# A change to a kernel

A Trainium2 kernel in raw Bass for eight cores. Each change is traced through the code before it is run; then its result is given, and at the end why.

## The inputs

From the reference program:

~~~python
kernel_name = 'mk_xattn_seq_d2_seqx_r8_c4b142'
~~~

The reference program's inputs, by name, type and shape, before any split over the cores:

~~~text
x: float32 [16, 256, 128]
ctx_768: float32 [16, 64, 96]
L0_xattn_pre_w1: float32 [96, 128]
L0_xattn_pre_w2: float32 [128, 128]
L0_xattn_norm_w: float32 [4, 128]
L0_xattn_in_proj_w: float32 [4, 512, 128]
L0_xattn_conv_w: float32 [4, 256, 4]
L0_xattn_conv_b: float32 [4, 256]
L0_xattn_x_proj_w: float32 [4, 40, 256]
L0_xattn_dt_proj_w: float32 [4, 256, 8]
L0_xattn_dt_proj_b: float32 [4, 256]
L0_xattn_A_log: float32 [4, 256, 16]
L0_xattn_D_param: float32 [4, 256]
L0_xattn_out_proj_w: float32 [4, 128, 256]
L0_xattn_final_norm_w: float32 [128]
L1_xattn_Wq1: float32 [128, 1024]
L1_xattn_Wk1: float32 [128, 1024]
L1_xattn_Wv1: float32 [128, 1024]
L1_xattn_Wo1: float32 [1024, 128]
L1_xattn_bo1: float32 [128]
L1_xattn_Wq2: float32 [128, 1024]
L1_xattn_Wk2: float32 [96, 1024]
L1_xattn_Wv2: float32 [96, 1024]
L1_xattn_Wo2: float32 [1024, 128]
L1_xattn_bo2: float32 [128]
L1_xattn_Wp: float32 [128, 1024]
L1_xattn_bp: float32 [1024]
L1_xattn_Wf: float32 [512, 128]
L1_xattn_bf: float32 [128]
L1_xattn_g1: float32 [128]
L1_xattn_b1: float32 [128]
L1_xattn_g2: float32 [128]
L1_xattn_b2: float32 [128]
L1_xattn_g3: float32 [128]
L1_xattn_b3: float32 [128]
~~~

## The kernel

This version passes the check below. Parts that the changes do not touch are left out, as marked.

~~~python
import concourse.bass as bass
from concourse import mybir
from contextlib import ExitStack
fp32 = mybir.dt.float32
ALU = mybir.AluOpType
ACT = mybir.ActivationFunctionType
AX = mybir.AxisListType
CORES = 8
P = 128
B = 16 // CORES
S = 256
SC = 64
T = S + SC
CD = 96
L = 4
DI = 256
NH = DI // P
NS = 16
DC = 4
DR = 8
EPS = 1e-5
BANK = 512
SIZES = [3, 3, 3, 3, 3, 1]
NG = len(SIZES)
STARTS = [sum(SIZES[:g]) for g in range(NG)]
PIECES = [(h, STARTS[g], n) for h in range(NH) for g, n in enumerate(SIZES)]
NP = len(PIECES)
STEPS = L * B
RING = 6
HRING = 8
PRING = 2
POOL_PIECES = (2, 4, 10)
DVE_PIECES = tuple(i for i in range(NP) if i not in POOL_PIECES)
NPOOL, NDVE = len(POOL_PIECES), len(DVE_PIECES)
BC = 2 * NS
XPW = BC + DR
DTROW = BC
U_RMS, U_XI, U_XP, U_Z, U_DT = 0, 1, 3, (4, 5), 6
NU = 8
CH_NORM, CH_BIAS, CH_D, NCH = 0, 1, 1 + NH, 1 + 2 * NH
def mamba_phase(nc, H, X, XN, vec, eye, ones, ctxT, dram):
    ctx = ExitStack()
    with ctx:
        def sb(name, shape, dt=fp32):
            return ctx.enter_context(nc.sbuf_tensor(name, shape, dt))
        def sem(name):
            return ctx.enter_context(nc.semaphore(name))
        eps, nil = sb("eps", [P, 1]), sb("nil", [P, max(SIZES), 1])
        ip = sb("ip", [P, L, 2 * DI])
        cw = sb("cw", [P, L, DC, DI])
        Wxp = sb("Wxp", [P, L, NH, XPW])
        Wdt = sb("Wdt", [P, L, DI])
        Wop = sb("Wop", [P, L, NH, P])
        ch = sb("ch", [P, L, NCH])
        A = sb("A", [P, L * NH * NS])
        dg = sb("dg", [P, 2, NH, P])
        sq = sb("sq", [P, T])
        rs = sb("rs", [P, T])
        xn = sb("xn", [P, T + DC - 1])
        F = sb("F", [P, T])
        u = sb("u", [P, 2, NH, T])
        sz = sb("sz", [P, 2, NH, T])
        dt = sb("dt", [P, 2, NH, T])
        dtu = sb("dtu", [P, 2, NH, T])
        Bb = sb("Bb", [P, NS, T])
        Cb = sb("Cb", [P, 2, NS, T])
        dA = sb("dA", [P, RING, max(SIZES), T])
        dB = sb("dB", [P, PRING, max(SIZES), T])
        hs = sb("hs", [P, HRING, max(SIZES), T])
        yg = sb("yg", [P, NH, T])
        w1, w2, pre = hs[0:CD, HRING - 1, 0, 0:P], hs[:, HRING - 1, 1, 0:P], hs[:, HRING - 1, 2, 0:B * SC]
        psB = [ctx.enter_context(nc.psum_tensor(f"psB{i}", [P, 2 * BANK], fp32)) for i in range(2)]
        psY = ctx.enter_context(nc.psum_tensor("psY", [P, BANK], fp32))
        psV = ctx.enter_context(nc.psum_tensor("psV", [P, BANK], fp32))
        psP = [ctx.enter_context(nc.psum_tensor(f"psP{i}", [P, BANK], fp32)) for i in range(2)]
        pre_in, x_in, small_in, eye_in = sem("pre_in"), sem("x_in"), sem("small_in"), sem("eye_in")
        front_in = [sem(f"front_in{l}") for l in range(L)]
        proj_in = [sem(f"proj_in{l}") for l in range(L)]
        later_in = sem("later_in")
        rows_stored = sem("rows_stored")
        b_in = [sem(f"b_in{g}") for g in range(NG)]
        c_in = [[sem(f"c_in{par}_{g}") for g in range(NG)] for par in range(2)]
        consts_set, zero_set, idle_set = sem("consts_set"), sem("zero_set"), sem("idle_set")
        pre_mm, pre_act = sem("pre_mm"), sem("pre_act")
        folded, a_exp, a_ready = sem("folded"), sem("a_exp"), sem("a_ready")
        h_updated, sq_ready, rstd_ready, xn_ready = sem("h_updated"), sem("sq_ready"), sem("rstd_ready"), sem("xn_ready")
        proj_done, proj_evac = sem("proj_done"), sem("proj_evac")
        dtu_ready, v_ready = sem("dtu_ready"), sem("v_ready")
        drive_done, pdrive_done = sem("drive_done"), sem("pdrive_done")
        dA_ready, pdA_ready, scan_done = sem("dA_ready"), sem("pdA_ready"), sem("scan_done")
        dg_set, z_done, reduce_done, g_ready = sem("dg_set"), sem("z_done"), sem("reduce_done"), sem("g_ready")
        out_done = sem("out_done")
        fin_sq, fin_sum, fin_ln, fin_rs = sem("fin_sq"), sem("fin_sum"), sem("fin_ln"), sem("fin_rs")
        fin_x, fin_xc, fin_scaled = sem("fin_x"), sem("fin_xc"), sem("fin_scaled")
        block = ctx.enter_context(nc.Block())
        def first_needed(U):
            return SC if U // B == L - 1 else 0
        def seq(U):
            return H[:, U % B, :]
        def drives(U, i):
            return U * NDVE + DVE_PIECES.index(i) + 1
        def pdrives(U, i):
            return U * NPOOL + POOL_PIECES.index(i) + 1
        def flat(t, n):
            return t[:, 0:n * T].rearrange("p (n t) -> p n t", t=T)
        fb = (STEPS - 2) % B
        fsq, frs, fxc, fsum = sq[:, 0:S], rs[:, 0:S], xn[:, 0:S], psP[1][:, 0:S]
        @block.sync
        def _(sp):
            for dst, src in ((w1, dram["pre_w1"]), (ctxT[:], dram["ctxT"]), (w2, dram["pre_w2"])):
                sp.dma_start(dst, src).then_inc(pre_in, 16)
            sp.dma_start(H[:, :, SC:T], dram["xT"]).then_inc(x_in, 16)
            for dst, src in ((ones[:], dram["ones"]), (ch[:], dram["ch"]), (A[:], dram["al"])):
                sp.dma_start(dst, src).then_inc(small_in, 16)
            def front_weights(l):
                for dst, src in ((ip[:, l], dram["ip"][l]), (cw[:, l], dram["cw"](l))):
                    sp.dma_start(dst, src).then_inc(front_in[l], 16)
            def proj_weights(l):
                for dst, src in ((Wxp[:, l], dram["xp"][l]), (Wdt[DTROW:DTROW + DR + 1, l], dram["dtw"][l]),
                                 (Wop[:, l], dram["op"][l])):
                    sp.dma_start(dst, src).then_inc(proj_in[l], 16)
            def spread(f):
                t0 = first_needed(f)
                sp.wait_ge(proj_evac, f * NU + U_XP + 1)
                sp.dma_start(dram["bc"][f], F[0:BC, :]).then_inc(rows_stored, 16)
                sp.wait_ge(rows_stored, 16 * (f + 1))
                def b_rows(g):
                    n0, n = STARTS[g], SIZES[g]
                    if f >= 1:
                        if NG + g in POOL_PIECES:
                            sp.wait_ge(pdrive_done, pdrives(f - 1, NG + g))
                        else:
                            sp.wait_ge(drive_done, drives(f - 1, NG + g))
                    sp.dma_start(Bb[:, n0:n0 + n, :],
                                 dram["bc"][f:f + 1, n0:n0 + n, :].broadcast_to([P, n, T])).then_inc(b_in[g], 16)
                def c_rows(g):
                    n0, n = STARTS[g], SIZES[g]
                    if f >= 2:
                        sp.wait_ge(z_done, (f - 2) * NP + NG + g + 1)
                    sp.dma_start(Cb[:, f % 2, n0:n0 + n, t0:],
                                 dram["bc"][f:f + 1, NS + n0:NS + n0 + n, t0:].broadcast_to([P, n, T - t0])
                                 ).then_inc(c_in[f % 2][g], 16)
                for g in range(4):
                    b_rows(g)
                c_rows(0)
                b_rows(4)
                b_rows(5)
                for g in range(1, NG):
                    c_rows(g)
            front_weights(0)
            proj_weights(0)
            sp.dma_start(eye[:], dram["eye"]).then_inc(eye_in, 16)
            front_weights(1)
            front_weights(2)
            for f in range(STEPS):
                spread(f)
                if f + 1 < L:
                    if f + 1 > 2:
                        front_weights(f + 1)
                    proj_weights(f + 1)
                elif f + 1 == L:
                    for dst, src in dram["later"]:
                        sp.dma_start(dst, src).then_inc(later_in, 16)
            sp.wait_ge(later_in, 16 * len(dram["later"]))
        @block.gpsimd
        def _(pool):
            nc.gpsimd.memset(eps[:], EPS)
            nc.gpsimd.memset(nil[:], 0.0)
            nc.gpsimd.memset(xn[:, 0:DC - 1], 0.0).then_inc(consts_set, 1)
            def times_u(f, h):
                pool.wait_ge(proj_evac, f * NU + U_DT + h + 1)
                if f >= 2:
                    pool.wait_ge(v_ready, (f - 2) * NH + h + 1)
                nc.gpsimd.tensor_tensor(dtu[:, f % 2, h], dt[:, f % 2, h], u[:, f % 2, h],
                                        ALU.mult).then_inc(dtu_ready, 1)
            def drive(U, i):
                h, n0, n = PIECES[i]
                k = pdrives(U, i) - 1
                pool.wait_ge(b_in[i % NG], 16 * (U + 1))
                pool.wait_ge(dtu_ready, U * NH + h + 1)
                if k >= PRING:
                    before = (k - PRING) // NPOOL * NP + POOL_PIECES[(k - PRING) % NPOOL]
                    pool.wait_ge(scan_done, before + 1)
                nc.gpsimd.tensor_tensor(dB[:, k % PRING, 0:n], Bb[:, n0:n0 + n, :],
                                        dtu[:, U % 2, h:h + 1, :].broadcast_to([P, n, T]),
                                        ALU.mult).then_inc(pdrive_done, 1)
            def times_c(U, i):
                h, n0, n = PIECES[i]
                t0 = first_needed(U)
                if h == 0:
                    pool.wait_ge(c_in[U % 2][i], 16 * (U // 2 + 1))
                pool.wait_ge(scan_done, U * NP + i + 1)
                r = (U * NP + i) % HRING
                nc.gpsimd.tensor_tensor(hs[:, r, 0:n, t0:], hs[:, r, 0:n, t0:], Cb[:, U % 2, n0:n0 + n, t0:],
                                        ALU.mult).then_inc(z_done, 1)
            def fold(l):
                pool.wait_ge(front_in[l], 16 * 2)
                nc.gpsimd.tensor_tensor(cw[:, l], ip[:, l, 0:DI].unsqueeze(1).broadcast_to([P, DC, DI]), cw[:, l],
                                        ALU.mult).then_inc(folded, 1)
            def skip_weights(l):
                if l >= 2:
                    pool.wait_ge(reduce_done, (l - 1) * B * NP)
                nc.gpsimd.tensor_tensor(dg[:, l % 2], eye[:].unsqueeze(1).broadcast_to([P, NH, P]),
                                        ch[:, l, CH_D:CH_D + NH].unsqueeze(2).broadcast_to([P, NH, P]),
                                        ALU.mult).then_inc(dg_set, 1)
            pool.wait_ge(folded, 1)
            fold(1)
            for h in range(NH):
                times_u(0, h)
            fold(2)
            pool.wait_ge(small_in, 16 * 3)
            pool.wait_ge(eye_in, 16)
            skip_weights(0)
            skip_weights(1)
            for U in range(STEPS):
                f = U + 1
                drive(U, 2)
                if U > 0:
                    times_u(U, 1)
                times_c(U, 0)
                drive(U, 4)
                for i in range(1, 7):
                    times_c(U, i)
                if U % B == 0 and 2 <= U // B + 1 < L:
                    if U // B + 1 > 2:
                        fold(U // B + 1)
                    skip_weights(U // B + 1)
                times_c(U, 7)
                drive(U, 10)
                if f < STEPS:
                    times_u(f, 0)
                times_c(U, 8)
                times_c(U, 9)
                times_c(U, 10)
                times_c(U, 11)
        @block.scalar
        def _(act):
            act.wait_ge(pre_mm, 1)
            nc.scalar.activation(pre, psP[0][:, 0:B * SC], ACT.Silu).then_inc(pre_act, 1)
            act.wait_ge(pre_mm, 2)
            nc.scalar.activation(H[:, :, 0:SC], psP[1][:, 0:B * SC].rearrange("p (b t) -> p b t", t=SC),
                                 ACT.Copy).then_inc(pre_act, 1)
            nc.scalar.preload_act_table_set("natural_log_exp_and_others")
            act.wait_ge(consts_set, 1)
            act.wait_ge(small_in, 16 * 3)
            nc.scalar.activation(A[:], A[:], ACT.Exp).then_inc(a_exp, 1)
            act.wait_ge(a_exp, 1)
            nc.scalar.activation(A[:], A[:], ACT.Copy, scale=-1.0).then_inc(a_ready, 1)
            def evac(f, q, out, func=ACT.Identity, t0=0, **kw):
                act.wait_ge(proj_done, f * NU + q + 1)
                nc.scalar.activation(out, psP[q % 2][:out.shape[0], t0:T], func, **kw).then_inc(proj_evac, 1)
            def square(f):
                if f < B:
                    act.wait_ge(x_in, 16)
                    act.wait_ge(pre_act, 2)
                    nc.scalar.activation(sq[:], seq(f), ACT.Square).then_inc(sq_ready, 1)
                else:
                    act.wait_ge(out_done, f - B + 1)
                    nc.scalar.activation(sq[:], psP[1][:, 0:T], ACT.Square).then_inc(sq_ready, 1)
            def residual(U):
                t0 = first_needed(U)
                act.wait_ge(out_done, U + 1)
                nc.scalar.activation(seq(U)[:, t0:], psP[1][:, t0:T], ACT.Copy).then_inc(h_updated, 1)
            def rstd(f):
                evac(f, U_RMS, rs[:], ACT.Ln, scale=1.0 / P, bias=eps[:])
                act.wait_ge(proj_evac, f * NU + U_RMS + 1)
                nc.scalar.activation(psP[U_RMS][:, 0:T], rs[:], ACT.Exp, scale=-0.5).then_inc(rstd_ready, 1)
            def front_out(f):
                par, l, t0 = f % 2, f // B, first_needed(f)
                nc.scalar.preload_act_table_set("silu_and_others")
                if f >= 2:
                    act.wait_ge(g_ready, (f - 1) * NH)
                for h in range(NH):
                    evac(f, U_XI + h, u[:, par, h, :], ACT.Silu, bias=ch[:, l, CH_BIAS + h:CH_BIAS + h + 1])
                if f >= 1:
                    act.wait_ge(rows_stored, 16 * f)
                evac(f, U_XP, F[0:XPW, :])
                for h in range(NH):
                    evac(f, U_Z[h], sz[:, par, h, t0:], ACT.Silu, t0)
                nc.scalar.preload_act_table_set("softplus")
                if f >= 2:
                    act.wait_ge(dtu_ready, (f - 1) * NH)
                    act.wait_ge(dA_ready, (f - 1) * NDVE)
                    act.wait_ge(pdA_ready, (f - 1) * NPOOL)
                for h in range(NH):
                    evac(f, U_DT + h, dt[:, par, h], ACT.Softplus)
                nc.scalar.preload_act_table_set("natural_log_exp_and_others")
            def drive_input(U, h):
                act.wait_ge(dtu_ready, U * NH + h + 1)
                if U > 0 or h > 0:
                    act.wait_ge(drive_done, drives(U, NG - 1) if h else drives(U - 1, NP - 1))
                nc.scalar.activation(psV[:, 0:T], dtu[:, U % 2, h], ACT.Copy).then_inc(v_ready, 1)
            def decay(U, i):
                h, n0, n = PIECES[i]
                l = U // B
                act.wait_ge(proj_evac, U * NU + U_DT + h + 1)
                if i in POOL_PIECES:
                    act.wait_ge(scan_done, U * NP + i - 1)
                    dst, ready = flat(psB[i % 2], n), pdA_ready
                    nc.scalar.activation(dst[:, :, 0:1], nil[:, 0:n], ACT.Copy)
                else:
                    k = drives(U, i) - 1
                    if k >= RING:
                        before = (k - RING) // NDVE * NP + DVE_PIECES[(k - RING) % NDVE]
                        act.wait_ge(scan_done, before + 1)
                    dst, ready = dA[:, k % RING, 0:n], dA_ready
                for m in range(n):
                    a = (l * NH + h) * NS + n0 + m
                    last = nc.scalar.activation(dst[:, m, 1:T], dt[:, U % 2, h, 1:T], ACT.Exp, scale=A[:, a:a + 1])
                last.then_inc(ready, 1)
            def fin_square(j):
                if j == 0:
                    act.wait_ge(h_updated, STEPS - 1)
                else:
                    act.wait_ge(fin_xc, 1)
                nc.scalar.activation(fsq, fxc if j else H[:, fb, SC:T], ACT.Square).then_inc(fin_sq, 1)
            def fin_deviation(j):
                act.wait_ge(fin_sum, (1, 3)[j])
                nc.scalar.activation(frs, fsum, ACT.Ln, bias=eps[:], scale=1.0 / P).then_inc(fin_ln, 1)
                act.wait_ge(fin_ln, j + 1)
                nc.scalar.activation(frs, frs, ACT.Exp, scale=-0.5).then_inc(fin_rs, 1)
            act.wait_ge(a_ready, 1)
            square(0)
            rstd(0)
            front_out(0)
            decay(0, 0)
            drive_input(0, 0)
            decay(0, 1)
            for U in range(STEPS):
                f = U + 1
                for i in (3, 5, 6, 2, 7, 8, 9):
                    decay(U, i)
                if f < STEPS:
                    square(f)
                    if U > 0:
                        residual(U - 1)
                    rstd(f)
                decay(U, 4)
                drive_input(U, 1)
                if f < STEPS:
                    front_out(f)
                else:
                    residual(U - 1)
                    fin_square(0)
                    fin_deviation(0)
                    fin_square(1)
                    fin_deviation(1)
                decay(U, 10)
                decay(U, 11)
# ... lines 350 to 355 left out
        def _(dve):
# ... lines 357 to 360 left out
            def normalise(f):
                dve.wait_ge(rstd_ready, f + 1)
                if f >= B:
                    dve.wait_ge(h_updated, f - B + 1)
                l = f // B
                nc.vector.scalar_tensor_tensor(xn[:, DC - 1:], seq(f), ch[:, l, CH_NORM:CH_NORM + 1], psP[U_RMS][:, 0:T],
                                               ALU.mult, ALU.mult).then_inc(xn_ready, 1)
            def gate(U, h):
                t0 = first_needed(U)
                dve.wait_ge(reduce_done, U * NP + (h + 1) * NG)
                nc.vector.tensor_tensor(yg[:, h, t0:], sz[:, U % 2, h, t0:], psY[:, t0:T], ALU.mult).then_inc(g_ready, 1)
            def drive(U, i):
                h, n0, n = PIECES[i]
                dve.wait_ge(b_in[i % NG], 16 * (U + 1))
                dve.wait_ge(v_ready, U * NH + h + 1)
                if U * NP + i >= 2:
                    dve.wait_ge(scan_done, U * NP + i - 1)
                nc.vector.tensor_tensor(flat(psB[i % 2], n), Bb[:, n0:n0 + n, :],
                                        psV[:, 0:T].unsqueeze(1).broadcast_to([P, n, T]),
                                        ALU.mult).then_inc(drive_done, 1)
# ... lines 381 to 388 left out
                    dve.wait_ge(pdA_ready, k + 1)
                    drive = dB[:, k % PRING, 0:n].rearrange("p n t -> p (n t)")
                else:
                    k = drives(U, i) - 1
                    dve.wait_ge(drive_done, k + 1)
                    dve.wait_ge(dA_ready, k + 1)
                    decays = dA[:, k % RING, 0:n].rearrange("p n t -> p (n t)")
                nc.vector.tensor_tensor_scan(hs[:, (U * NP + i) % HRING, 0:n].rearrange("p n t -> p (n t)"),
                                             decays, drive, 0.0, ALU.mult, ALU.add).then_inc(scan_done, 1)
            def fin_norm():
                dve.wait_ge(later_in, 16 * len(dram["later"]))
                dve.wait_ge(fin_rs, 1)
                nc.vector.scalar_tensor_tensor(X[:, fb], H[:, fb, SC:T], vec[:, V_FN:V_FN + 1], frs, ALU.mult,
                                               ALU.mult).then_inc(fin_x, 1)
            def fin_centre():
                dve.wait_ge(fin_sum, 2)
                nc.vector.scalar_tensor_tensor(fxc, fsum, -1.0 / P, X[:, fb], ALU.mult, ALU.add).then_inc(fin_xc, 1)
            def fin_scale():
                dve.wait_ge(fin_rs, 2)
                nc.vector.scalar_tensor_tensor(fxc, fxc, vec[:, V_G:V_G + 1], frs, ALU.mult,
                                               ALU.mult).then_inc(fin_scaled, 1)
                dve.wait_ge(fin_scaled, 1)
                nc.vector.tensor_scalar(XN[:, fb], fxc, vec[:, V_B:V_B + 1], None, ALU.add)
            dve.wait_ge(small_in, 16 * 3)
            dve.wait_ge(front_in[0], 16 * 2)
            nc.vector.tensor_tensor(cw[:, 0], ip[:, 0, 0:DI].unsqueeze(1).broadcast_to([P, DC, DI]), cw[:, 0],
                                    ALU.mult).then_inc(folded, 1)
            dve.wait_ge(consts_set, 1)
            normalise(0)
            drive(0, 0)
            scan(0, 0)
            drive(0, 1)
            for U in range(STEPS):
                f = U + 1
                if U > 0:
                    scan(U, 0)
                scan(U, 1)
                if U > 0:
                    gate(U - 1, 1)
                drive(U, 3)
                scan(U, 2)
                scan(U, 3)
                if f < STEPS:
                    normalise(f)
                drive(U, 5)
                scan(U, 4)
                if f == STEPS:
# ... lines 436 to 453 left out
                if f < STEPS:
                    drive(f, 0)
                    drive(f, 1)
            gate(STEPS - 1, 1)
        @block.tensor
        def _(pe):
            def keep_warm(n):
                data = hs[:, 0, 0:2].rearrange("p n t -> p (n t)")
                for _ in range(n):
                    nc.tensor.matmul(psB[1][:, 0:BANK], data[:, 0:P], data[:, 0:BANK], start=True, stop=True)
            def keep_busy(n):
                for _ in range(n):
                    nc.tensor.matmul(psP[0][:], ones[:], ip[:, 0, :], start=True, stop=True)
            pe.wait_ge(idle_set, 1)
            keep_warm(2)
            pe.wait_ge(pre_in, 16 * 3)
            nc.tensor.matmul(psP[0][:, 0:B * SC], w1, ctxT[:], start=True, stop=True).then_inc(pre_mm, 1)
            pe.wait_ge(pre_act, 1)
            nc.tensor.matmul(psP[1][:, 0:B * SC], w2, pre, start=True, stop=True).then_inc(pre_mm, 1)
            keep_warm(2)
            pe.wait_ge(pre_act, 2)
            pe.wait_ge(consts_set, 1)
            pe.wait_ge(zero_set, 1)
            pe.wait_ge(small_in, 16 * 3)
            def use(f, q):
                if f * NU + q >= 2:
                    pe.wait_ge(proj_evac, f * NU + max(q - 1, 0))
                return psP[q % 2]
            def rms(f):
                bank = use(f, U_RMS)
                pe.wait_ge(sq_ready, f + 1)
                nc.tensor.matmul(bank[:, 0:T], ones[:], sq[:], start=True, stop=True).then_inc(proj_done, 1)
            def in_x(f, h):
                bank = use(f, U_XI + h)
                pe.wait_ge(xn_ready, f + 1)
                pe.wait_ge(folded, f // B + 1)
                for t in range(DC):
                    last = nc.tensor.matmul(bank[:, 0:T], cw[:, f // B, t, h * P:(h + 1) * P], xn[:, t:t + T],
                                            start=(t == 0), stop=(t == DC - 1))
                last.then_inc(proj_done, 1)
            def in_z(f, h):
                t0 = first_needed(f)
                bank = use(f, U_Z[h])
                nc.tensor.matmul(bank[:, t0:T], ip[:, f // B, DI + h * P:DI + (h + 1) * P], xn[:, DC - 1 + t0:],
                                 start=True, stop=True).then_inc(proj_done, 1)
            def x_proj(f):
                bank = use(f, U_XP)
                pe.wait_ge(proj_evac, f * NU + U_XI + NH)
                pe.wait_ge(proj_in[f // B], 16 * 3)
                for h in range(NH):
                    last = nc.tensor.matmul(bank[0:XPW, 0:T], Wxp[:, f // B, h, :], u[:, f % 2, h, :],
                                            start=(h == 0), stop=(h == NH - 1))
                last.then_inc(proj_done, 1)
            def dt_proj(f, h):
                bank = use(f, U_DT + h)
                pe.wait_ge(proj_evac, f * NU + U_XP + 1)
                rows = slice(DTROW, DTROW + DR + 1)
                nc.tensor.matmul(bank[:, 0:T], Wdt[rows, f // B, h * P:(h + 1) * P], F[rows, :],
                                 start=True, stop=True).then_inc(proj_done, 1)
            def reduce(U, i):
                h, n0, n = PIECES[i]
                t0 = first_needed(U)
                if n0 == 0:
                    if U > 0 or h > 0:
                        pe.wait_ge(g_ready, U * NH + h)
                    pe.wait_ge(dg_set, U // B + 1)
                    nc.tensor.matmul(psY[:, t0:T], dg[:, U // B % 2, h, :], u[:, U % 2, h, t0:], start=True, stop=False)
# ... lines 521 to 525 left out
            def out_proj(U, h):
                t0 = first_needed(U)
                if h == 0:
                    pe.wait_ge(proj_evac, min(U + 2, STEPS) * NU)
                    if U == STEPS - 1:
                        pe.wait_ge(fin_ln, 2)
                    nc.tensor.matmul(psP[1][:, t0:T], eye[:], seq(U)[:, t0:], start=True, stop=False)
                pe.wait_ge(g_ready, U * NH + h + 1)
                last = nc.tensor.matmul(psP[1][:, t0:T], Wop[:, U // B, h, :], yg[:, h, t0:],
                                        start=False, stop=(h == NH - 1))
                if h == NH - 1:
                    last.then_inc(out_done, 1)
            def fin_sums(j):
                if j == 0:
                    pe.wait_ge(h_updated, STEPS - 1)
                if j == 1:
                    pe.wait_ge(fin_x, 1)
                else:
                    pe.wait_ge(fin_sq, 1 + j // 2)
                nc.tensor.matmul(fsum, ones[:], X[:, fb] if j == 1 else fsq, start=True, stop=True).then_inc(fin_sum, 1)
            rms(0)
            keep_warm(2)
# ... lines 548 to 553 left out
            dt_proj(0, 1)
            pe.wait_ge(eye_in, 16)
            for U in range(STEPS):
                f = U + 1
# ... lines 558 to 588 left out
HEADS = 16
DH = 64
INNER = HEADS * DH
PAIRS = HEADS // 2
QT = S // P
FFI = 4 * P
FC = FFI // P
TOK = B * S
QSCALE = DH ** -0.5
V_FN, V_G, V_B, V_BO, V_BF, V_BP, NVEC = 0, 1, 4, 7, 9, 10, 18
NQKV = 12
RINGP = 4
HALF = PAIRS // 2
CG = 2 * QT
def attention_phase(nc, H, X, XN, eye, ones, ctxT, vec, wq, wk, wv, wo, load, ca, ff, out):
    ctx = ExitStack()
    with ctx:
        def sb(name, shape):
            return ctx.enter_context(nc.sbuf_tensor(name, shape, fp32))
        def sem(name):
            return ctx.enter_context(nc.semaphore("at_" + name))
        def bank(name):
            return ctx.enter_context(nc.psum_tensor("at_" + name, [P, BANK], fp32))
# ... lines 612 to 621 left out
        oT = sb("oT", [P, 2, PAIRS, S])
        kT, vT = sb("kT", [P, PAIRS, B * SC]), sb("vT", [P, PAIRS, B * SC])
        G = sb("G", [P, B, PAIRS, 2, SC])
        VW = sb("VW", [P, B, PAIRS, P])
        cmax = sb("cmax", [P, CG, HEADS // 2])
        csum, cinv = sb("csum", [P, CG, HEADS // 2]), sb("cinv", [P, CG, HEADS // 2])
        cp = sb("cp", [P, CG, HEADS // 2, SC])
        cpT = sb("cpT", [P, 2, HALF, S])
        gl, m = sb("gl", [P, B, FC, S]), sb("m", [P, B, FC, S])
# ... lines 631 to 650 left out
        NJ = B * PAIRS
        NH2 = B * HEADS
        NC = B * CG
        def ln(which, b):
            return which * B + b - 1
        def cunit(n):
            return n // CG, n % CG // QT, n % QT
        def gate_bank(b, two):
            return bO[two] if b == 0 else (bR, bW)[two]
        @block.sync
        def _(sp):
            for dst, src in load[0]:
                sp.dma_start(dst, src).then_inc(ca_in, 16)
            for dst, src in load[1]:
                sp.dma_start(dst, src).then_inc(ff_in, 16)
            for b in range(B):
                sp.wait_ge(y_done, b + 1)
                sp.dma_start(out[:, b * S:(b + 1) * S], y[:, b]).then_inc(stored, 16)
            sp.wait_ge(ca_in, 16 * len(load[0]))
            sp.wait_ge(ff_in, 16 * len(load[1]))
            sp.wait_ge(stored, 16 * B)
        @block.gpsimd
        def _(pool):
            nc.gpsimd.memset(eps[:], EPS).then_inc(eps_set, 1)
            nc.gpsimd.tensor_tensor(hsq[:], H[:, 1, SC:T], H[:, 1, SC:T], ALU.mult).then_inc(h_sq, 1)
            def normalise(h):
                pool.wait_ge(rinv_done, h + 1)
                r = h % RINGP
                nc.gpsimd.tensor_tensor(pr[:, r], pr[:, r], rinv[:, :, h % HEADS:h % HEADS + 1].broadcast_to([P, QT, S]),
                                        ALU.mult).then_inc(norm_done, 1)
            def cnormalise(n):
                pool.wait_ge(cinv_done, n + 1)
                t = cp[:, n % CG]
                nc.gpsimd.tensor_tensor(t, t, cinv[:, n % CG, :].unsqueeze(2).broadcast_to([P, HEADS // 2, SC]),
                                        ALU.mult).then_inc(cnorm_done, 1)
            for h in range(NH2):
                normalise(h)
            for n in range(NC):
                cnormalise(n)
        @block.tensor
        def _(pe):
            def rms():
                pe.wait_ge(h_sq, 1)
                nc.tensor.matmul(bS[1][:, 0:S], ones[:], hsq[:], start=True, stop=True).then_inc(h_sum, 1)
            def mean(which, b):
                if which == 0:
                    pe.wait_ge(x_ready, b)
                    dst = bT[b]
                else:
                    pe.wait_ge(wo_evac if which == 1 else co_evac, b + 1)
                    dst = bR
                nc.tensor.matmul(dst[:, 0:S], ones[:], X[:, b], start=True, stop=True).then_inc(mean_sum, 1)
            def variance(which, b):
                pe.wait_ge(sq_ready, ln(which, b) + 1)
                dst = bO[b] if which == 0 else bR
                nc.tensor.matmul(dst[:, 0:S], ones[:], xsq[:, b], start=True, stop=True).then_inc(var_sum, 1)
            def proj_bank(b, n):
                return bW if b == 0 and n % 2 else bR
# ... lines 709 to 729 left out
            def scores(h):
                b, p2, lo = h // HEADS, h % HEADS // 2, h % 2 * DH
                if h >= 2:
                    pe.wait_ge(exp_done, h - 1)
                if h % HEADS == 0:
                    pe.wait_ge(q_evac, b * 4 + 4)
                    pe.wait_ge(kv_evac, b * 8 + 8)
                for t in range(QT):
                    last = nc.tensor.matmul(bS[h % 2][:, t * S:(t + 1) * S], q[lo:lo + DH, b % 2, p2, t * P:(t + 1) * P],
                                            k[lo:lo + DH, b % 2, p2, :], start=True, stop=True)
                last.then_inc(s_done, 1)
            def transposes(h):
                if h >= 2:
                    pe.wait_ge(t_evac, h - 1)
                pe.wait_ge(norm_done, h + 1)
                for kt in range(QT):
                    for t in range(QT):
                        last = nc.tensor.transpose(bT[h % 2][:, kt * S + t * P:kt * S + (t + 1) * P],
                                                   pr[:, h % RINGP, t, kt * P:(kt + 1) * P], eye[:])
                last.then_inc(t_done, 1)
# ... lines 750 to 760 left out
            def output(b):
                pe.wait_ge(o_evac, (b + 1) * PAIRS)
                for p2 in range(PAIRS):
                    last = nc.tensor.matmul(bW[:, 0:S], wo[:, p2, :], oT[:, b % 2, p2, :],
                                            start=(p2 == 0), stop=(p2 == PAIRS - 1))
                last.then_inc(wo_done, 1)
            def context_kv(w, part, dst):
                for i in range(HALF):
                    c = (part * HALF + i) * P
                    last = nc.tensor.matmul(dst[:, i * B * SC:(i + 1) * B * SC], w[:, c:c + P], ctxT[:],
                                            start=True, stop=True)
                last.then_inc(ctx_done, 1)
            def context_g(part):
                for i in range(HALF):
                    for e, dst in enumerate((bR, bW)):
                        lo, p2 = e * DH, part * HALF + i
                        last = nc.tensor.matmul(dst[:, i * B * SC:(i + 1) * B * SC], wq2[lo:lo + DH, p2, :],
                                                kT[lo:lo + DH, p2, :], start=True, stop=True)
                last.then_inc(ctx_done, 1)
            def context_vw(r):
# ... lines 781 to 787 left out
                for i in range(HALF):
                    for e in range(2):
                        lo, p2 = e * DH, part * HALF + i
                        last = nc.tensor.matmul(bO[e][lo:lo + DH, i * P:(i + 1) * P], vT[lo:lo + DH, p2, b * SC:(b + 1) * SC],
                                                wo2[lo:lo + DH, p2, :], start=True, stop=True)
                last.then_inc(ctx_done, 1)
# ... lines 794 to 805 left out
            def ctransposes(n):
                if n < 2:
                    pe.wait_ge(t_evac, NH2)
                else:
                    pe.wait_ge(ct_evac, n - 1)
                pe.wait_ge(cnorm_done, n + 1)
                for i in range(HALF):
                    last = nc.tensor.transpose(bT[n % 2][:, i * P:(i + 1) * P],
                                               cp[:, n % CG, 2 * i:2 * i + 2, :].rearrange("p e s -> p (e s)"), eye[:])
                last.then_inc(ct_done, 1)
# ... lines 816 to 828 left out
            def chunks(b, two, dst, first):
                for e in range(2):
                    lo = first + (2 * two + e) * P
                    last = nc.tensor.matmul(dst[:, e * S:(e + 1) * S], wp[:, lo:lo + P], XN[:, b], start=True, stop=True)
                return last
            def gate(b, two):
                if two == 0:
                    pe.wait_ge(xn_ready, ln(2, b) + 1)
                    if b == 0:
                        pe.wait_ge(ctx_act, 10)
                        pe.wait_ge(ctx_dve, 6)
                elif b > 0:
                    pe.wait_ge(co_evac, B)
                chunks(b, two, gate_bank(b, two), FFI).then_inc(g_done, 1)
            def value(b, two):
                if b == 0:
                    pe.wait_ge(csub_done, NC)
                else:
                    pe.wait_ge(m_done, (b - 1) * FC + 2 * two + 2)
                chunks(b, two, bS[two], 0).then_inc(a_done, 1)
            def feed(b):
                if b == 0:
                    pe.wait_ge(ct_evac, NC)
                for c in range(FC):
                    pe.wait_ge(m_done, b * FC + c + 1)
                    last = nc.tensor.matmul(bT[b][:, 0:S], wf[:, c, :], m[:, b, c, :], start=(c == 0), stop=(c == FC - 1))
                last.then_inc(f_done, 1)
# ... lines 856 to 943 left out
        def _(act):
            act.wait_ge(eps_set, 1)
            def rsqrt_mean(i, r, src, summed, logged, ready):
                act.wait_ge(summed, i + 1)
                nc.scalar.activation(r, src[:, 0:S], ACT.Ln, bias=eps[:], scale=1.0 / P).then_inc(logged, 1)
                act.wait_ge(logged, i + 1)
                nc.scalar.activation(r, r, ACT.Exp, scale=-0.5).then_inc(ready, 1)
            def square(which, b):
                act.wait_ge(xc_ready, ln(which, b) + 1)
                nc.scalar.activation(xsq[:, b], xc[:, b], ACT.Square).then_inc(sq_ready, 1)
            def deviation(which, b):
                rsqrt_mean(ln(which, b), rs[:, b], bO[b] if which == 0 else bR, var_sum, ln_done, rs_ready)
            def q_out(b, n):
                act.wait_ge(proj_done, b * NQKV + n + 1)
                src = bW if b == 0 and n % 2 else bR
                nc.scalar.activation(q[:, b % 2, 2 * n:2 * n + 2, :].rearrange("p a s -> p (a s)"), src[:],
                                     ACT.Copy, scale=QSCALE).then_inc(q_evac, 1)
            def probabilities(h):
                act.wait_ge(max_done, h + 1)
                if h >= RINGP:
                    act.wait_ge(t_done, h - RINGP + 1)
                for t in range(QT):
                    last = nc.scalar.activation(pr[:, h % RINGP, t, :], bS[h % 2][:, t * S:(t + 1) * S], ACT.Exp,
                                                bias=nmax[:, h % HEADS, t:t + 1],
                                                accum_out=rsum[:, t, h % HEADS:h % HEADS + 1])
                last.then_inc(exp_done, 1)
            def heads_out(J):
                act.wait_ge(av_done, J + 1)
                nc.scalar.activation(oT[:, J // PAIRS % 2, J % PAIRS, :], bO[J % 2][:, 0:S], ACT.Copy).then_inc(o_evac, 1)
            def keys_out(part):
                act.wait_ge(ctx_done, part + 1)
                nc.scalar.activation(kT[:, part * HALF:(part + 1) * HALF].rearrange("p a s -> p (a s)"),
                                     (bR, bW)[part][:], ACT.Copy, scale=QSCALE).then_inc(ctx_act, 1)
            def g_out(part):
                act.wait_ge(ctx_done, 5 + part)
                for e, src in enumerate((bR, bW)):
                    nc.scalar.activation(G[:, :, part * HALF:(part + 1) * HALF, e, :].rearrange("p b a s -> p a b s"),
                                         src[:].rearrange("p (a b s) -> p a b s", b=B, s=SC), ACT.Copy).then_inc(ctx_act, 1)
            def vw_out(r):
                act.wait_ge(ctx_done, 7 + r)
                nc.scalar.activation(VW[0:DH, r // 2, r % 2 * HALF:(r % 2 + 1) * HALF, :].rearrange("p a d -> p (a d)"),
                                     bO[0][0:DH, :], ACT.Copy).then_inc(ctx_act, 1)
            def cexponentials(n):
                act.wait_ge(csub_done, n + 1)
                t = cp[:, n % CG].rearrange("p h s -> p (h s)")
                nc.scalar.activation(t, t, ACT.Exp).then_inc(cexp_done, 1)
            def cprobs_out(n):
                b, part, t = cunit(n)
                act.wait_ge(ct_done, n + 1)
                if 2 * b + part >= 2:
                    act.wait_ge(co_half, 2 * b + part - 1)
                nc.scalar.activation(cpT[:, (2 * b + part) % 2, :, t * P:(t + 1) * P],
                                     bT[n % 2][:].rearrange("p (a s) -> p a s", s=P), ACT.Copy).then_inc(ct_evac, 1)
            def gelu(b):
                for c in range(FC):
                    act.wait_ge(g_done, b * FC // 2 + c // 2 + 1)
                    nc.scalar.activation(gl[:, b, c, :], gate_bank(b, c // 2)[:, c % 2 * S:(c % 2 + 1) * S], ACT.Gelu,
                                         bias=vec[:, V_BP + FC + c:V_BP + FC + c + 1]).then_inc(gelu_done, 1)
# ... lines 1002 to 1056 left out
        def _(dve):
            def rmsnorm(b):
                dve.wait_ge(h_rs, b)
                nc.vector.scalar_tensor_tensor(X[:, b], H[:, b, SC:T], vec[:, V_FN:V_FN + 1], hrs[:],
                                               ALU.mult, ALU.mult).then_inc(x_ready, 1)
            def centre(which, b):
                dve.wait_ge(mean_sum, ln(which, b) + 1)
                src = bT[b] if which == 0 else bR
                nc.vector.scalar_tensor_tensor(xc[:, b], src[:, 0:S], -1.0 / P, X[:, b],
                                               ALU.mult, ALU.add).then_inc(xc_ready, 1)
            def scale_shift(which, b):
                i = ln(which, b)
                dve.wait_ge(rs_ready, i + 1)
                nc.vector.scalar_tensor_tensor(xc[:, b], xc[:, b], vec[:, V_G + which:V_G + which + 1], rs[:, b],
                                               ALU.mult, ALU.mult).then_inc(scaled, 1)
                dve.wait_ge(scaled, i + 1)
                nc.vector.tensor_scalar(XN[:, b], xc[:, b], vec[:, V_B + which:V_B + which + 1], None,
                                        ALU.add).then_inc(xn_ready, 1)
            def kv_out(b, n):
                dve.wait_ge(proj_done, b * NQKV + 4 + n + 1)
                if n < 4:
                    dst = k[:, b % 2, 2 * n:2 * n + 2, :].rearrange("p a s -> p (a s)")
                else:
                    dst = v[:, b % 2, (n - 4) // 2, n % 2 * BANK:(n % 2 + 1) * BANK]
                src = bW if b == 0 and n % 2 else bR
                nc.vector.tensor_copy(dst, src[:]).then_inc(kv_evac, 1)
            def maximum(h):
                dve.wait_ge(s_done, h + 1)
                nc.vector.tensor_reduce(nmax[:, h % HEADS, :], bS[h % 2][:].rearrange("p (t s) -> p t s", s=S), axis=AX.X,
                                        op=ALU.max, negate=True).then_inc(max_done, 1)
            def inverse(h):
                dve.wait_ge(exp_done, h + 1)
                c = slice(h % HEADS, h % HEADS + 1)
                nc.vector.reciprocal(rinv[:, :, c], rsum[:, :, c]).then_inc(rinv_done, 1)
            def probs_out(h):
                dve.wait_ge(t_done, h + 1)
                if h >= RINGP:
                    dve.wait_ge(av_done, h // 2 - 1)
                nc.vector.tensor_copy(prT[:, h % RINGP].rearrange("p a s -> p (a s)"), bT[h % 2][:]).then_inc(t_evac, 1)
            def residual(b, done, count, bias, added):
                dve.wait_ge(done, count)
                nc.vector.scalar_tensor_tensor(X[:, b], bW[:, 0:S], vec[:, bias:bias + 1], X[:, b],
                                               ALU.add, ALU.add).then_inc(added, 1)
            def values_out(part):
                dve.wait_ge(ctx_done, 3 + part)
                nc.vector.tensor_copy(vT[:, part * HALF:(part + 1) * HALF].rearrange("p a s -> p (a s)"),
                                      (bR, bW)[part][:]).then_inc(ctx_dve, 1)
            def vw_out(r):
                dve.wait_ge(ctx_done, 7 + r)
                nc.vector.tensor_copy(VW[DH:P, r // 2, r % 2 * HALF:(r % 2 + 1) * HALF, :].rearrange("p a d -> p (a d)"),
                                      bO[1][DH:P, :]).then_inc(ctx_dve, 1)
            def subtract_max(n):
                s = bS[n % 2][:].rearrange("p (h s) -> p h s", s=SC)
                dve.wait_ge(cs_done, n + 1)
                nc.vector.tensor_reduce(cmax[:, n % CG, :], s, axis=AX.X, op=ALU.max).then_inc(cmax_done, 1)
                dve.wait_ge(cmax_done, n + 1)
                if n >= CG:
                    dve.wait_ge(ct_done, n - CG + 1)
                nc.vector.tensor_tensor(cp[:, n % CG], s, cmax[:, n % CG, :].unsqueeze(2).broadcast_to([P, HEADS // 2, SC]),
                                        ALU.subtract).then_inc(csub_done, 1)
            def sums(n):
                dve.wait_ge(cexp_done, n + 1)
                nc.vector.tensor_reduce(csum[:, n % CG, :], cp[:, n % CG], axis=AX.X, op=ALU.add).then_inc(csum_done, 1)
                dve.wait_ge(csum_done, n + 1)
                nc.vector.reciprocal(cinv[:, n % CG, :], csum[:, n % CG, :]).then_inc(cinv_done, 1)
            def gated(b):
                for c in range(FC):
                    dve.wait_ge(a_done, b * FC // 2 + c // 2 + 1)
                    dve.wait_ge(gelu_done, b * FC + c + 1)
                    nc.vector.scalar_tensor_tensor(m[:, b, c, :], bS[c // 2][:, c % 2 * S:(c % 2 + 1) * S],
                                                   vec[:, V_BP + c:V_BP + c + 1], gl[:, b, c, :],
                                                   ALU.add, ALU.mult).then_inc(m_done, 1)
            def finish(b):
                dve.wait_ge(f_done, b + 1)
                nc.vector.scalar_tensor_tensor(y[:, b], bT[b][:, 0:S], vec[:, V_BF:V_BF + 1], X[:, b],
                                               ALU.add, ALU.add).then_inc(y_done, 1)
# ... lines 1133 to 1192 left out
def build(nc, ins, out):
    ctx = ExitStack()
    with ctx:
        def sb(name, shape):
            return ctx.enter_context(nc.sbuf_tensor(name, shape, fp32))
        eye = sb("eye", [P, P])
        ones = sb("ones", [P, P])
        ctxT = sb("ctxT", [CD, B * SC])
        vec = sb("vec", [P, NVEC])
        H = sb("H", [P, B, T])
        X, XN = (sb(n, [P, B, S]) for n in ("X", "XN"))
# ... lines 1204 to 1207 left out
        def taps(l):
            s = ins["cw"][l:l + 1].rearrange("a k e -> a (k e)").broadcast_to([P, DC * DI])
            return s.rearrange("p (k e) -> p k e", e=DI)
        bc = nc.dram_tensor("bc_rows", (STEPS, 2 * NS, T), fp32).ap()
        dram = dict({k: ins[k] for k in ("eye", "ones", "ctxT", "pre_w1", "pre_w2", "xT", "ip", "xp", "dtw",
                                         "op", "al", "ch")}, cw=taps, later=later, bc=bc)
        mamba_phase(nc, H, X, XN, vec, eye, ones, ctxT, dram)
        wq2, wo2 = (sb(n, [P, PAIRS, P]) for n in ("wq2", "wo2"))
        wk2, wv2 = (sb(n, [CD, INNER]) for n in ("wk2", "wv2"))
        wp = sb("wp", [P, 2 * FFI])
        wf = sb("wf", [P, FC, P])
        load = ([(wk2[:], ins["wk2"]), (wv2[:], ins["wv2"]), (wq2[:], ins["wq2"]), (wo2[:], ins["wo2"])],
                [(wp[:], ins["wp"]), (wf[:], ins["wf"])])
        attention_phase(nc, H, X, XN, eye, ones, ctxT, vec, wq1, wk1, wv1, wo1, load, (wq2, wk2, wv2, wo2), (wp, wf), out)
def kernel(**inputs):
    import numpy as np
# ... lines 1224 to 1234 left out
    every = dict(
        ones=np.ones((P, P), np.float32), eye=np.eye(P, dtype=np.float32),
        pre_w1=m["pre_w1"], pre_w2=m["pre_w2"],
        ip=m["in_proj_w"].transpose(0, 2, 1),
        cw=m["conv_w"].transpose(0, 2, 1),
        xp=halves(xp), op=halves(m["out_proj_w"]),
        dtw=np.concatenate([m["dt_proj_w"].transpose(0, 2, 1), m["dt_proj_b"][:, None, :]], axis=1),
        al=m["A_log"].reshape(L, NH, P, NS).transpose(2, 0, 1, 3).reshape(P, L * NH * NS),
        ch=np.concatenate([m["norm_w"][:, :, None], chan(m["conv_b"]), chan(m["D_param"])], axis=2).transpose(1, 0, 2),
        vec=np.concatenate([col(v) for v in (m["final_norm_w"], t["g1"], t["g2"], t["g3"], t["b1"], t["b2"], t["b3"],
                                             t["bo1"], t["bo2"], t["bf"], t["bp"])], axis=1),
# ... lines 1246 to 1250 left out
    for c in range(CORES):
        own = slice(c * B, (c + 1) * B)
        arrays = dict(every, ctxT=np.ascontiguousarray(a["ctx_768"][own].reshape(B * SC, CD).T),
                      xT=np.ascontiguousarray(a["x"][own].transpose(2, 0, 1)))
        in_maps.append({f"in_{k}": v for k, v in arrays.items()})
    nc = bacc.Bacc("TRN2", target_bir_lowering=False, num_devices=1)
    ins = {k: nc.dram_tensor(f"in_{k}", v.shape, mybir.dt.from_np(v.dtype), kind="ExternalInput").ap()
           for k, v in arrays.items()}
    out = nc.dram_tensor("out_0", (P, TOK), fp32, kind="ExternalOutput").ap()
# ... lines 1260 to 1264 left out
~~~

## The check

Each version is built for the chip and then run in the instruction-level simulator with its race detector on. The run must end, and the outputs must be finite and agree with the reference within bounds. A version can fail by a data race, a semaphore race, a deadlock, NaN or inf, wrong values, a read of memory that it has not written, or a refusal by the build. The simulator fills memory that was never written with NaN and refuses most reads of bytes that still belong to an earlier tile.

## Change 1, to the kernel above

~~~diff
--- before.py
+++ after.py
@@ -74,6 +74,7 @@
         psV = ctx.enter_context(nc.psum_tensor("psV", [P, BANK], fp32))
         psP = [ctx.enter_context(nc.psum_tensor(f"psP{i}", [P, BANK], fp32)) for i in range(2)]
         pre_in, x_in, small_in, eye_in = sem("pre_in"), sem("x_in"), sem("small_in"), sem("eye_in")
+        a_in, z_in = sem("a_in"), sem("z_in")
         front_in = [sem(f"front_in{l}") for l in range(L)]
         proj_in = [sem(f"proj_in{l}") for l in range(L)]
         later_in = sem("later_in")
@@ -109,9 +110,12 @@
         def _(sp):
             for dst, src in ((w1, dram["pre_w1"]), (ctxT[:], dram["ctxT"]), (w2, dram["pre_w2"])):
                 sp.dma_start(dst, src).then_inc(pre_in, 16)
-            sp.dma_start(H[:, :, SC:T], dram["xT"]).then_inc(x_in, 16)
-            for dst, src in ((ones[:], dram["ones"]), (ch[:], dram["ch"]), (A[:], dram["al"])):
+            sp.dma_start(H[:, 0, SC:T], dram["xT"][:, 0]).then_inc(x_in, 16)
+            for dst, src in ((ones[:], dram["ones"]), (ch[:], dram["ch"])):
                 sp.dma_start(dst, src).then_inc(small_in, 16)
+            sp.dma_start(ip[:, 0, 0:DI], dram["ip"][0][:, 0:DI]).then_inc(front_in[0], 16)
+            sp.dma_start(cw[:, 0], dram["cw"](0)).then_inc(front_in[0], 16)
+            sp.dma_start(ip[:, 0, DI:], dram["ip"][0][:, DI:]).then_inc(z_in, 16)
             def front_weights(l):
                 for dst, src in ((ip[:, l], dram["ip"][l]), (cw[:, l], dram["cw"](l))):
                     sp.dma_start(dst, src).then_inc(front_in[l], 16)
@@ -147,8 +151,9 @@
                 b_rows(5)
                 for g in range(1, NG):
                     c_rows(g)
-            front_weights(0)
             proj_weights(0)
+            sp.dma_start(A[:], dram["al"]).then_inc(a_in, 16)
+            sp.dma_start(H[:, 1, SC:T], dram["xT"][:, 1]).then_inc(x_in, 16)
             sp.dma_start(eye[:], dram["eye"]).then_inc(eye_in, 16)
             front_weights(1)
             front_weights(2)
@@ -208,7 +213,7 @@
             for h in range(NH):
                 times_u(0, h)
             fold(2)
-            pool.wait_ge(small_in, 16 * 3)
+            pool.wait_ge(small_in, 16 * 2)
             pool.wait_ge(eye_in, 16)
             skip_weights(0)
             skip_weights(1)
@@ -237,21 +242,18 @@
         def _(act):
             act.wait_ge(pre_mm, 1)
             nc.scalar.activation(pre, psP[0][:, 0:B * SC], ACT.Silu).then_inc(pre_act, 1)
-            act.wait_ge(pre_mm, 2)
-            nc.scalar.activation(H[:, :, 0:SC], psP[1][:, 0:B * SC].rearrange("p (b t) -> p b t", t=SC),
-                                 ACT.Copy).then_inc(pre_act, 1)
             nc.scalar.preload_act_table_set("natural_log_exp_and_others")
-            act.wait_ge(consts_set, 1)
-            act.wait_ge(small_in, 16 * 3)
-            nc.scalar.activation(A[:], A[:], ACT.Exp).then_inc(a_exp, 1)
-            act.wait_ge(a_exp, 1)
-            nc.scalar.activation(A[:], A[:], ACT.Copy, scale=-1.0).then_inc(a_ready, 1)
+            def decay_rates():
+                act.wait_ge(a_in, 16)
+                nc.scalar.activation(A[:], A[:], ACT.Exp).then_inc(a_exp, 1)
+                act.wait_ge(a_exp, 1)
+                nc.scalar.activation(A[:], A[:], ACT.Copy, scale=-1.0).then_inc(a_ready, 1)
             def evac(f, q, out, func=ACT.Identity, t0=0, **kw):
                 act.wait_ge(proj_done, f * NU + q + 1)
                 nc.scalar.activation(out, psP[q % 2][:out.shape[0], t0:T], func, **kw).then_inc(proj_evac, 1)
             def square(f):
                 if f < B:
-                    act.wait_ge(x_in, 16)
+                    act.wait_ge(x_in, 16 * (f + 1))
                     act.wait_ge(pre_act, 2)
                     nc.scalar.activation(sq[:], seq(f), ACT.Square).then_inc(sq_ready, 1)
                 else:
@@ -319,10 +321,12 @@
                 nc.scalar.activation(frs, fsum, ACT.Ln, bias=eps[:], scale=1.0 / P).then_inc(fin_ln, 1)
                 act.wait_ge(fin_ln, j + 1)
                 nc.scalar.activation(frs, frs, ACT.Exp, scale=-0.5).then_inc(fin_rs, 1)
-            act.wait_ge(a_ready, 1)
+            act.wait_ge(consts_set, 1)
             square(0)
             rstd(0)
             front_out(0)
+            decay_rates()
+            act.wait_ge(a_ready, 1)
             decay(0, 0)
             drive_input(0, 0)
             decay(0, 1)
@@ -409,7 +413,10 @@
                                                ALU.mult).then_inc(fin_scaled, 1)
                 dve.wait_ge(fin_scaled, 1)
                 nc.vector.tensor_scalar(XN[:, fb], fxc, vec[:, V_B:V_B + 1], None, ALU.add)
-            dve.wait_ge(small_in, 16 * 3)
+            dve.wait_ge(pre_mm, 2)
+            nc.vector.tensor_copy(H[:, :, 0:SC], psP[1][:, 0:B * SC].rearrange("p (b t) -> p b t", t=SC)
+                                  ).then_inc(pre_act, 1)
+            dve.wait_ge(small_in, 16 * 2)
             dve.wait_ge(front_in[0], 16 * 2)
             nc.vector.tensor_tensor(cw[:, 0], ip[:, 0, 0:DI].unsqueeze(1).broadcast_to([P, DC, DI]), cw[:, 0],
                                     ALU.mult).then_inc(folded, 1)
@@ -474,7 +481,7 @@
             pe.wait_ge(pre_act, 2)
             pe.wait_ge(consts_set, 1)
             pe.wait_ge(zero_set, 1)
-            pe.wait_ge(small_in, 16 * 3)
+            pe.wait_ge(small_in, 16 * 2)
             def use(f, q):
                 if f * NU + q >= 2:
                     pe.wait_ge(proj_evac, f * NU + max(q - 1, 0))
@@ -494,6 +501,8 @@
             def in_z(f, h):
                 t0 = first_needed(f)
                 bank = use(f, U_Z[h])
+                if f == 0:
+                    pe.wait_ge(z_in, 16)
                 nc.tensor.matmul(bank[:, t0:T], ip[:, f // B, DI + h * P:DI + (h + 1) * P], xn[:, DC - 1 + t0:],
                                  start=True, stop=True).then_inc(proj_done, 1)
             def x_proj(f):
~~~

### Trace

**Step 1. The diff, hunk by hunk.**
- Names: adds semaphores `a_in` and `z_in`.
- Sync, head: the single `xT` load on `x_in` becomes a load of `H[:, 0, SC:T]`. `small_in` now covers two loads (`ones`, `ch`). Layer 0 of `ip` is split into columns 0:256 on `front_in[0]` and 256:512 on `z_in`, and `cw[:, 0]` stays on `front_in[0]`.
- Sync, later: `front_weights(0)` goes. After `proj_weights(0)` come `A` on `a_in` and `H[:, 1, SC:T]` on `x_in`.
- Pool: the `small_in` threshold goes from 48 to 32.
- Scalar, head: the copy of the context columns into `H` and two waits go. The work on `A` moves into `decay_rates`.
- Scalar, `square`: waits `16 * (f + 1)` on `x_in`.
- Scalar, start: a `consts_set` wait, and `decay_rates()` after `front_out(0)`.
- Vector: gains the copy from `psP[1]` into `H[:, :, 0:SC]`, incrementing `pre_act`. Its `small_in` threshold becomes 32.
- Tensor: the `small_in` threshold becomes 32, and `in_z` waits for `z_in` at `f == 0`.

**Step 2. `small_in`, `front_in[0]`, `a_in`.** `small_in` has two DMAs, total 32, and its three printed waiters ask for 32, so each needs every increment. `front_in[0]` has two DMAs, total 32: the vector engine asks for 32. `a_in` has one DMA of 16 and one waiter at 16. All three are full-total waits, which no subset of increments can meet.

**Step 3. Scalar lost its `small_in` wait. Does it read `ch` unguarded?** `front_out(0)` reads `ch[:, l, CH_BIAS + h...]` as bias. Its `evac(0, 1, ...)` waits `proj_done >= 2`. The tensor engine waits `small_in >= 32` before `rms(0)`, whose matmul makes the first increment. The order therefore passes through the tensor engine, and `ch` has landed. `nil` and `eps` are covered by `act.wait_ge(consts_set, 1)`, which now stands before `square(0)`.

**Step 4. `A`.** The DMA writes it, `decay_rates` waits 16, exponentiates, waits `a_exp`, negates and increments `a_ready`; `act.wait_ge(a_ready, 1)` precedes `decay(0, 0)`. The Exp runs after `front_out` has preloaded `natural_log_exp_and_others`. No other printed instruction reads `A`.

**Step 5. The vector copy out of `psP[1]`.** The source is `[P, 2, 64]` from 128 columns, the destination `H[:, :, 0:64]`, both fp32 over 128 partitions; the vector engine may read PSUM and write SBUF. Writer of the source: the second matmul, incrementing `pre_mm` to 2, which `dve.wait_ge(pre_mm, 2)` awaits. The next writer of `psP[1]` is `in_x(0, 0)`, after `pe.wait_ge(pre_act, 2)`. The `keep_warm(2)` in between writes `psB[1]`, another bank. The xT loads write columns 64:320, disjoint from this copy.

`pre_act` now has two incrementing engines. Can `pre_act >= 1` be met by the wrong one? The vector increment follows `pre_mm >= 2`, and that matmul follows `pe.wait_ge(pre_act, 1)`. Hence scalar's increment is always the first, and the value 2 needs both.

**Step 6. Does the moved copy make a cycle?** Vector waits on `pre_mm` 2; tensor needs `idle_set`, `pre_in` and scalar's Silu. The lines that set `idle_set` and `zero_set` are not printed, so nothing is concluded from them. Pool waits `folded >= 1` after its own memsets, which set `consts_set` first. No cycle appears in printed lines.

**Step 7. The split of `ip`.** `in_x(0, h)` uses `cw[:, 0]`, folded from `ip[:, 0, 0:DI]` after `front_in[0] >= 32`. `in_z(0, h)` reads columns 256:512 after `pe.wait_ge(z_in, 16)`, one DMA. `keep_busy` reads all of `ip[:, 0, :]`; no printed line calls it, so its place relative to `z_in` cannot be settled here.

**Step 8. `x_in`. Can `x_in >= 16` be reached without the first load having landed?** The increments:
- `sp.dma_start(H[:, 0, SC:T], ...).then_inc(x_in, 16)`
- `sp.dma_start(H[:, 1, SC:T], dram["xT"][:, 1]).then_inc(x_in, 16)`

The waits: `square(0)` asks for 16, `square(1)` for 32. The second is a full total and is sound.

For the first, sync must not issue the second DMA until the first load has landed or the 16 has been consumed. Between the two, sync issues `ones`, `ch`, the front half of `ip`, `cw`, the z half, three projection weights and `A`. None of these is preceded by a `wait_ge`: the first sync wait is in `spread(0)`, on `proj_evac`, later still. So both `x_in` DMAs may be in flight together.

Nine DMAs lie between them on the one queue. Does that order their completion? The Trainium skill's page on DMA bandwidth and descriptors says it does not: a DMA is spread over up to 16 engines that finish independently, completion is not FIFO per issuing engine, and two DMAs in flight on one semaphore let the later one's engine increments fill the earlier one's count. With 128 partitions on both sides, k is 16, so 15 increments of the first load plus one of the second make 16 while one engine's share of `H[:, 0]` is still missing.

**Step 9. Does anything else hold `square(0)` back until the first load has landed?** Its other waits are `consts_set` and `pre_act >= 2`. `pre_act` rests on `pre_in` and the two matmuls, none of which depends on `x_in`. Nothing closes it. `nc.scalar.activation(sq[:], seq(f), ACT.Square)` reads `H[:, 0, 64:320]`, and `normalise(0)` reads it again after `rstd_ready`.

**Step 10. Are other partial waits in the kernel of the same kind?** `rows_stored` waits on sync itself before the next store. `b_in[g]` at trip f is issued after `drive_done` or `pdrive_done` of trip f-1, whose drive had waited for the earlier count. `c_in` has one semaphore per parity and group, and trip f waits for `z_done` of trip f-2. Each of these keeps a second DMA from the same semaphore until the earlier count is used. Only the new `x_in` pair has no such order.

**Step 11. Weighing.** The `x_in` wait at 16 can be met by increments of either load, on the program's structure alone and whatever the timing. It is also the earliest suspicious event, before the first square. The unordered read of `H[:, 0]` is the consequence of that ambiguous wait, so a data race is the second label. The shapes, the PSUM handover, `A`, and the scalar engine's lost wait all closed. The forecast is a semaphore race on `x_in`.

Verdict before the run: it fails with a semaphore race (chance of passing: 7 in 100).

### Result

The version failed with a semaphore race.

~~~text
SemaphoreRace: Activation (I-691) waits for semaphore $101 x_in >= 16, which can be met by SP (I-55) (incremented it to 16) and also by SP (I-65) (incremented it to 32): on hardware the wait may pass after either.
~~~

## Trying a fix

Step 8 found this fault: I-691 is the wait of square(0), x_in >= 16; I-55 loads H[:, 0, SC:T], and I-65, ten SP instructions later, loads H[:, 1, SC:T]. Nothing orders I-65 after that wait or after I-55's completion, so each load needs its own semaphore.

~~~diff
--- before.py
+++ after.py
@@ -75,5 +75,5 @@
         psP = [ctx.enter_context(nc.psum_tensor(f"psP{i}", [P, BANK], fp32)) for i in range(2)]
         pre_in, x_in, small_in, eye_in = sem("pre_in"), sem("x_in"), sem("small_in"), sem("eye_in")
-        a_in, z_in = sem("a_in"), sem("z_in")
+        a_in, z_in, x1_in = sem("a_in"), sem("z_in"), sem("x1_in")
         front_in = [sem(f"front_in{l}") for l in range(L)]
         proj_in = [sem(f"proj_in{l}") for l in range(L)]
@@ -154,5 +154,5 @@
             proj_weights(0)
             sp.dma_start(A[:], dram["al"]).then_inc(a_in, 16)
-            sp.dma_start(H[:, 1, SC:T], dram["xT"][:, 1]).then_inc(x_in, 16)
+            sp.dma_start(H[:, 1, SC:T], dram["xT"][:, 1]).then_inc(x1_in, 16)
             sp.dma_start(eye[:], dram["eye"]).then_inc(eye_in, 16)
             front_weights(1)
@@ -254,5 +254,5 @@
             def square(f):
                 if f < B:
-                    act.wait_ge(x_in, 16 * (f + 1))
+                    act.wait_ge((x_in, x1_in)[f], 16)
                     act.wait_ge(pre_act, 2)
                     nc.scalar.activation(sq[:], seq(f), ACT.Square).then_inc(sq_ready, 1)
~~~

Each of the two semaphores now counts one DMA of 16, and square(0) and square(1) each wait for the full total. B is 2, so the index f stays at 0 or 1. The early load of H[:, 0] is kept, and no wait forms a cycle. One semaphore more is a small risk. A larger one is keep_busy: it reads all of ip[:, 0, :], and a call in a left-out line before z_in is awaited would be a data race. Chance of passing: 86 in 100.

The patched version passed the check.

The pass confirms that one semaphore per load removes the ambiguous wait; the patched version was not run on a chip. The patch cures the fault and gives up no overlap. It costs one semaphore more. A sync wait for `x_in` 16 before the second load would also order the pair, but would hold sync's later DMAs back. The simulator reported nothing on `keep_busy`, whose calls are not printed.

## Why change 1 failed

The deciding rule is in the message and on the Trainium skill's page on DMA bandwidth and descriptors: two DMAs in flight on one semaphore can fill each other's count. Before the change a single `xT` load supplied all 16, which protected the same wait. A chip could be harmed too: `square(0)` could read part of `H[:, 0]` before it lands (not run).

The trace in hindsight. The forecast was right, by the right cause. Step 8 decided it and holds: its nine intervening DMAs recount correctly (`ones`, `ch`, two `ip` halves, `cw`, three projection weights, `A`), as does 15 + 1 = 16. Step 9 rightly found no other guard for `square(0)`. The data race ranked second in step 11 is the same fault's consequence; the patched version's separate semaphores remove it. Steps 6 and 7 left `idle_set`, `zero_set` and the place of `keep_busy` open because their lines are not printed; the run of the patched version, which keeps those hunks of change 1, raises no complaint there in the simulator.

To carry over. When one DMA is split into several that keep its semaphore, check every wait below the full total: unless the issuer waits between the DMAs until the earlier one has landed, or until that wait has passed, a later one can help meet it, however many DMAs lie between.
